# A change to a kernel

A Trainium2 kernel in raw Bass. Each change is traced through the code before it is run; then its result is given, and at the end why.

## The inputs

From the reference program:

~~~python
kernel_name = 'mk_flamingo_gated_d4_seqx_r8_5f686c'
~~~

The reference program's inputs, by name, type and shape:

~~~text
x: float32 [8, 128, 512]
ctx_4096: float32 [8, 128, 512]
mask_BxSxS2_bk0: bool [8, 128, 128]
g_xattn: float32 [4]
g_ffn: float32 [4]
L0_xattn_position_bias: float32 [32, 128, 128]
L0_xattn_ln_weight: float32 [512]
L0_xattn_w_q: float32 [4096, 512]
L0_xattn_w_k: float32 [4096, 512]
L0_xattn_w_v: float32 [4096, 512]
L0_xattn_w_out: float32 [512, 4096]
L0_ffn_W_base: float32 [512, 512]
L0_ffn_b_base: float32 [512]
L0_ffn_W_router: float32 [8, 512]
L0_ffn_A_stack: float32 [8, 16, 512]
L0_ffn_B_stack: float32 [8, 512, 16]
L1_xattn_Wq: float32 [1536, 512]
L1_xattn_Wk: float32 [384, 512]
L1_xattn_Wv: float32 [384, 512]
L1_xattn_Wo: float32 [512, 1536]
L1_ffn_W_base: float32 [512, 512]
L1_ffn_b_base: float32 [512]
L1_ffn_W_gate: float32 [8, 512]
L1_ffn_A: float32 [8, 16, 512]
L1_ffn_B: float32 [8, 512, 16]
L2_xattn_Wq: float32 [512, 512]
L2_xattn_bq: float32 [512]
L2_xattn_Wk: float32 [512, 512]
L2_xattn_bk: float32 [512]
L2_ffn_weight_q: int32 [512, 512]
L2_ffn_scale: float32 [512, 8]
L2_ffn_zp: float32 [512, 8]
L2_ffn_bias: float32 [512]
L3_xattn_Wq: float32 [512, 512]
L3_xattn_bq: float32 [512]
L3_xattn_Wk: float32 [512, 128]
L3_xattn_bk: float32 [128]
L3_xattn_Wv: float32 [512, 128]
L3_xattn_bv: float32 [128]
L3_xattn_Wo: float32 [512, 512]
L3_xattn_bo: float32 [512]
L3_ffn_w_gate: float32 [256, 512]
L3_ffn_s_wgate: float32 [256]
L3_ffn_w_up: float32 [256, 512]
L3_ffn_s_wup: float32 [256]
L3_ffn_w_down: float32 [512, 256]
L3_ffn_s_wdown: float32 [512]
L3_ffn_inv_gate: float32 [512]
L3_ffn_inv_up: float32 [512]
L3_ffn_inv_inter: float32 [256]
~~~

## The kernel

This version passes the check below. Parts that the changes do not touch are left out, as marked.

~~~python
from contextlib import ExitStack
import concourse.bass as bass
from concourse import mybir
F32 = mybir.dt.float32
F32R = mybir.dt.float32r
BF16 = mybir.dt.bfloat16
U8 = mybir.dt.uint8
U32 = mybir.dt.uint32
I32 = mybir.dt.int32
ALU = mybir.AluOpType
ACT = mybir.ActivationFunctionType
AX_X = mybir.AxisListType.X
P = 128
NB = 8
D = 512
# ... lines 16 to 22 left out
NHP = H0 // 2
# ... lines 24 to 40 left out
QK_UNITS, V_UNITS = 8, NB
UNITS_0 = QK_UNITS + V_UNITS
UNITS_2 = 2 * QK_UNITS + V_UNITS
UNITS_ALL = UNITS_0 + NHP // 2 * QK_UNITS + (NHP // 2 - 1) * (QK_UNITS + V_UNITS)
PASSES = ((0, 0), (0, 1), (1, 0))
def build(nc, A, out):
    with ExitStack() as ctx:
        sems = {}
        def S(name):
            if name not in sems:
                sems[name] = ctx.enter_context(nc.semaphore(name))
            return sems[name]
        def sb(stack, name, shape, dt=F32):
            return stack.enter_context(nc.sbuf_tensor(name, shape, dt))
        banks2 = [ctx.enter_context(nc.psum_tensor(f"banks{k}", [P, 2, 512], F32)) for k in range(4)]
        def bank(n):
            return banks2[n // 2][:, n % 2, :]
        x_res = sb(ctx, "x_res", [P, NB, D])
# ... lines 59 to 61 left out
        gates = sb(ctx, "gates", [P, 8])
        ln_w = sb(ctx, "ln_w", [P, DC])
        stat = sb(ctx, "stat", [P, NB, 6])
        mv = sb(ctx, "mv", [P, NB, 2])
        ve = sb(ctx, "ve", [P, NB])
        rstd = sb(ctx, "rstd", [P, NB])
        ctx_a = ExitStack()
        xT = [sb(ctx_a, f"xT{l}", [P, DC, NB * P], F32R) for l in range(2)]
        cT = [sb(ctx_a, f"cT{l}", [P, DC, NB * P], F32R) for l in range(2)]
# ... lines 71 to 76 stand in the diff
            low = sb(ctx_a, f"w_{m}1", [P, w_cols[m]], F32R)
            w_part[m] = [sb(ctx_a, f"w_{m}0", [P, w_cols[m]], F32R), low]
        qT = sb(ctx_a, "qT", [P, 2, 2, NB * P])
        kT = sb(ctx_a, "kT", [P, 2, 2, NB * P])
        vA = sb(ctx_a, "vA", [P, NB, 4 * P])
        ctx_w = ExitStack()
        xw_all = sb(ctx_w, "xw_all", [P, 4, DC, P])
        ctx_w.close()
        atT = [sb(ctx_a, f"atT{l}", [P, 2, NB * P], F32R) for l in range(2)]
        sA = sb(ctx_a, "sA", [P, 2, 4, P])
# ... lines 87 to 94 left out
        wq_, wk_, wv_, wo_ = by_chunk("q"), by_chunk("k"), by_chunk("v"), by_head("o")
        wq_first, wo_final = by_chunk("o"), by_head("q")
        c_raw = kT[:].rearrange("p a h t -> p (a h) t")
        mask_raw = sA[:].rearrange("p a b k -> p (a b k)").bitcast(U8)[:, 0:NB * P].rearrange(
            "p (b k) -> p b k", b=NB)
        xr = qT[:].rearrange("p a h t -> p (a h t)").rearrange("p (b d) -> p b d", d=D)
# ... lines 101 to 104 left out
        ctx_a.close()
        ctx_b = ExitStack()
        ctx_f = ExitStack()
        ffn = {}
        ctx_g = ExitStack()
        ffn["f0"] = dict(base=sb(ctx_g, "f0base", [P, DC, D]), ra=sb(ctx_g, "f0ra", [P, DC, NE + NE * RANK]),
# ... lines 111 to 120 left out
        ffn["f1"] = dict(base=sb(ctx_g, "f1base", [P, DC, D]), ra=sb(ctx_g, "f1ra", [P, DC, NE + NE * RANK]),
                         up=sb(ctx_g, "f1up", [P, D]))
# ... lines 123 to 133 left out
        ctx_g = ExitStack()
        tb = {"f0": sb(ctx_g, "tb_f0", [P, D])}
        ctx_g.close()
        k1_lo[2] = sb(ctx_b, "k1_part1_2", [HD1, 2, 2 * P], F32R)
        tb.update({k: sb(ctx_b, "tb_" + k, [P, D]) for k in ("f1", "f2", "x3")})
        ctx_g = ExitStack()
        xn = sb(ctx_g, "xn", [P, 2, D])
        ctx_g.close()
        pT1_lo = sb(ctx_b, "pT1_part1", [P, 2, G1 * P], F32R)
        ctx_g = ExitStack()
        xnT = sb(ctx_g, "xnT", [P, DC, PT2])
        xb = sb(ctx_g, "xb", [P, 2, D])
        ctx_g.close()
        ctx_g = ExitStack()
        cTpp = [sb(ctx_g, "cT_part0", [P, DC, PT2], F32R), cT_lo]
        ctx_g.close()
# ... lines 150 to 160 left out
        ctx_g = ExitStack()
        hs = sb(ctx_g, "hs", [P, 2, P])
        hsT = sb(ctx_g, "hsT", [P, 2, P])
        ctx_g.close()
        k1_lo[3] = sb(ctx_b, "k1_part1_3", [HD1, 2, 2 * P], F32R)
        nm = sb(ctx_b, "nm", [P, 3, 8])
# ... lines 167 to 175 stand in the diff
        wo1 = sb(ctx_1, "wo1", [P, NCH * KV1, D])
        ctx_x = ExitStack()
        wq1_raw = sb(ctx_x, "wq1_raw", [P, DC, H1 * HD1])
        ctx_x.close()
        q1 = sb(ctx_1, "q1", [HD1, 2, G1, PT2], F32R)
        at1 = sb(ctx_1, "at1", [P, NCH * KV1, PT2])
        p1 = sb(ctx_1, "p1", [P, 2, G1, 2 * P])
        ctx_x = ExitStack()
        wk1_raw = sb(ctx_x, "wk1_raw", [P, DC, KV1 * HD1])
        wv1_raw = sb(ctx_x, "wv1_raw", [P, DC, KV1 * HD1])
        ctx_x.close()
        k1 = sb(ctx_1, "k1", [HD1, KV1, 2, 2 * P], F32R)
        v1 = sb(ctx_1, "v1", [P, 2, 2, KV1 * HD1], F32R)
        ctx_1.close()
        ctx_2 = ExitStack()
        ctx_g = ExitStack()
# ... lines 192 to 194 left out
        ctx_g.close()
# ... lines 196 to 201 left out
        ctx_g = ExitStack()
        f1p = [sb(ctx_g, f"f1base_{l}", [P, DC, D], F32R) for l in range(2)]
        ctx_g.close()
        ctx_g = ExitStack()
        wg3 = sb(ctx_g, "wg3", [P, DC, 2 * I3])
        wd3 = sb(ctx_g, "wd3", [P, IC3, D])
        ctx_g.close()
# ... lines 209 to 222 left out
        ctx_x = ExitStack()
# ... lines 224 to 254 left out
        ctx_p.close()
        ctx_2.close()
        ctx_b.close()
        x_dram = A["x"].rearrange("b s d -> s b d")
        out_dram = out.rearrange("b s d -> s b d")
        def row(ap):
            return ap.rearrange("(a n) -> a n", a=1).to_broadcast([P, ap.shape[0]])
# ... lines 262 to 269 left out
        def pairs_split(eng, body, third, fourth, end):
            with eng.Fori(0, NPAIR - 2) as i:
                body(i, False)
            third()
            body(NPAIR - 2, False)
            fourth()
# ... lines 276 to 281 stand in the diff
            def load(slot, source):
                sp.dma_start(w_raw[slot][:], source).then_inc(S(f"w{slot}_ld"), 16)
            def load_bias(n, par):
                if not (isinstance(n, int) and n < 2):
                    sp.wait_ge(S("s_added"), 4 * (n - 1))
                sp.dma_start(pbias[:, par], A["pbias"][n].rearrange("h q k -> q h k")).then_inc(S(f"pb{par}_ld"), 16)
            load("k", A["w0k"][0])
            for c in range(DC):
                sp.dma_start(c_raw[:, c, :], A["ctxT"][:, c, :]).then_inc(S(f"c{c}_loaded"), 16)
            load("v", A["w0v"][0])
            for k in range(NPAIR):
                sp.dma_start(x_res[:, 2 * k:2 * k + 2, :], x_dram[:, 2 * k:2 * k + 2, :]).then_inc(S(f"x{k}_loaded"), 16)
            load("o", A["w0q"][0])
            for k, g in enumerate(("g_xattn", "g_ffn")):
                sp.dma_start(gates[:, 4 * k:4 * k + 4], row(A[g])).then_inc(S("g_loaded"), 16)
            sp.dma_start(ln_w[:], A["ln_w"]).then_inc(S("g_loaded"), 16)
            sp.dma_start(mask_raw, A["mask"].rearrange("b q k -> q b k")).then_inc(S("m_loaded"), 16)
            load_bias(0, 0)
            load_bias(1, 1)
            load("q", A["w0q"][1])
            sp.wait_ge(S("pj"), 4)
            load("k", A["w0k"][1])
            sp.wait_ge(S("pj"), UNITS_0)
            load("o", A["w0o"][0])
            def step(p, par, base):
                sp.wait_ge(S("pj"), base + 4)
                load("q", A["w0q"][p + 2])
                load_bias(p + 2, par)
                sp.wait_ge(S("pj"), base + 8)
                load("k", A["w0k"][p + 2])
                sp.wait_ge(S("o_done"), NB * (p + 1) + 1)
                load("o", A["w0o"][p + 1])
            with sp.Fori(0, (NHP - 2) // 2) as it:
                sp.wait_ge(S("pj"), UNITS_0 + UNITS_2 * it)
# ... lines 316 to 321 stand in the diff
                w = ffn[f]
                sp.dma_start(w["ra"][:, :, 0:NE], A[f + "r"]).then_inc(S("ffn_ld"), 16)
                sp.dma_start(w["ra"][:, :, NE:], A[f + "a"]).then_inc(S("ffn_ld"), 16)
                sp.dma_start(w["base"][:], A[f + "base"]).then_inc(S("ffn_ld"), 16)
                sp.dma_start(w["up"][:], A[f + "up"]).then_inc(S("ffn_ld"), 16)
            def load_ctx(i):
                sp.dma_start(cTp[:], A["ctxT"][:, :, bass.ds(i * PT2, PT2)]).then_inc(S("cT_ld"), 16)
            load_ffn("f0")
# ... lines 330 to 336 stand in the diff
            sp.dma_start(wq1_raw[:], A["wq1"]).then_inc(S("wq1_ld"), 16)
            for t, n in ((wk1_raw, "wk1"), (wv1_raw, "wv1")):
                sp.dma_start(t[:], A[n]).then_inc(S("wkv1_ld"), 16)
            sp.dma_start(wo1[:], A["wo1"]).then_inc(S("wo1_ld"), 16)
            def next_ctx(n, i):
                sp.wait_ge(S("cT_used"), n)
                load_ctx(i)
            with sp.Fori(1, NPAIR) as i:
                next_ctx(i, i)
            sp.wait_ge(S("x1_s"), NB * KV1)
            load_ffn("f1")
            sp.wait_ge(S("res"), NB * (L1X + 1))
            next_ctx(NPAIR, 0)
            for m in "kq":
                sp.dma_start(raw2[m][:], A[f"w{m}2"]).then_inc(S("wkq2_ld"), 16)
            for t, n in ((bq2, "bq2"), (bk2, "bk2")):
                sp.dma_start(t[:], A[n]).then_inc(S("wkq2_ld"), 16)
            sp.dma_start(ctk[:], A["ctx"][0:2].rearrange("b s d -> s b d")).then_inc(S("ctk_ld"), 16)
            sp.dma_start(w2q[:], A["w2q"]).then_inc(S("f2_ld"), 16)
            for c in range(DC):
                for h in range(2):
                    g = 2 * c + h
                    for t, n in ((sc2, "sc2"), (zp2, "zp2")):
                        sp.dma_start(t[h * NGROUP:(h + 1) * NGROUP, c, :],
                                     A[n][g:g + 1, :].to_broadcast([NGROUP, D])).then_inc(S("f2_ld"), 16)
            for t, n in ((wq3, "wq3"), (wk3, "wk3"), (wv3, "wv3"), (wo3, "wo3"), (bq3, "bq3"), (bk3, "bk3")):
                sp.dma_start(t[:], A[n]).then_inc(S("x3_ld"), 16)
            sp.dma_start(bv3[:], row(A["bv3"])).then_inc(S("x3_ld"), 16)
            def next_ctk(i):
                sp.wait_ge(S("res"), NB * L2X + 2 * i)
                sp.dma_start(ctk[:], A["ctx"][bass.ds(2 * i, 2)].rearrange("b s d -> s b d")).then_inc(S("ctk_ld"), 16)
# ... lines 368 to 373 left out
            sp.dma_start(wg3[:, :, 0:I3], A["wg3"]).then_inc(S("f3_ld"), 16)
            sp.dma_start(wg3[:, :, I3:], A["wu3"]).then_inc(S("f3_ld"), 16)
            sp.dma_start(wd3[:], A["wd3"]).then_inc(S("f3_ld"), 16)
            for t, n in ((inv3[:, 0], "invg"), (inv3[:, 1], "invu"), (invi[:], "invi"), (sgu3[:, 0], "sg3"),
                         (sgu3[:, 1], "su3"), (sd3[:], "sd3")):
                sp.dma_start(t, row(A[n])).then_inc(S("f3_ld"), 16)
# ... lines 380 to 382 left out
            with sp.Fori(0, NB) as b:
                sp.wait_ge(S("res"), NB * L3F + b + 1)
                sp.dma_start(out_dram[:, b, :], x_res[:, b, :]).then_inc(S("stored"), 16)
            sp.wait_ge(S("stored"), 16 * NB)
        @block.gpsimd
        def _(pool):
# ... lines 389 to 394 left out
            def split(slot, n):
                pool.wait_ge(S(f"w{slot}_hi"), n + 1)
                pool.tensor_tensor(w_part[slot][1][:], w_raw[slot][:], w_part[slot][0][:].bitcast(F32),
                                   ALU.subtract).then_inc(S(f"w{slot}_lo"), 1)
# ... lines 399 to 418 left out
            def add_bias(L, i, t, js=(0, 1)):
                for j in js:
                    pool.wait_ge(S("res"), NB * L + 2 * i + j - 1)
                    pool.tensor_tensor(xb[:, j, :], x_res[:, 2 * i + j, :], t[:], ALU.add).then_inc(S("xb_ready"), 1)
            rsqrt(0)
            pool.wait_ge(S("tb_ready"), 1)
# ... lines 425 to 468 left out
            pool.wait_ge(S("res"), NB * (L2X + 1))
# ... lines 470 to 481 left out
            def f3_smooth(n, j, w):
                pool.wait_ge(S("f3_xh"), 2 * n + j + 1)
                pool.tensor_tensor(xs[:, j, w, :], xh[:, j, :], inv3[:, w, :], ALU.mult).then_inc(S("f3_xs"), 1)
            pool.wait_ge(S("f3_ld"), 9 * 16)
            pool.wait_ge(S("tb_ready"), 2)
            def x3_pool(i, first, last):
                for u in range(U3):
                    pool.wait_ge(S("x3_rs"), U3 * i + u + 1)
                    pool.tensor_tensor(p3[:, u % 3, 0:4], p3[:, u % 3, 0:4],
                                       rs[:, u % 3, 0:4].unsqueeze(2).to_broadcast([P, 4, P]),
                                       ALU.mult).then_inc(S("x3_p0"), 1)
# ... lines 493 to 514 left out
            def f3_add(i):
                for j in range(2):
                    pool.wait_ge(S("f3_yd"), 2 * i + j + 2)
                    pool.tensor_tensor(x_res[:, 2 * i + j, :], x_res[:, 2 * i + j, :], yd[:, j, :], ALU.add).then_inc(S("res"), 1)
            pairs(pool, f3_add)
        @block.scalar
        def _(act):
            def context_chunk(c):
                act.wait_ge(S(f"c{c}_loaded"), 16)
                act.activation(cT[0][:, c, :], c_raw[:, c, :], ACT.Copy).then_inc(S("c_hi"), 1)
            def round_w(slot, n):
                act.wait_ge(S(f"w{slot}_ld"), 16 * (n + 1))
                act.activation(w_part[slot][0][:], w_raw[slot][:], ACT.Copy).then_inc(S(f"w{slot}_hi"), 1)
            def store_qk(t, par, u, src, done):
                act.wait_ge(S("pj"), done)
                h, half = u // 2, u % 2
                act.activation(t[:, par, h, half * 512:(half + 1) * 512], src, ACT.Copy).then_inc(S("pj_out"), 1)
            def store_v(b, src, done):
                act.wait_ge(S("pj"), done)
                act.activation(vA[:, b, :], src, ACT.Copy).then_inc(S("pj_out"), 1)
            def store_unit(base, par, u):
                if u < QK_UNITS:
                    store_qk(qT if u < 4 else kT, par, u % 4, bank(u % 2), base + u + 1)
                else:
                    store_v(u - QK_UNITS, bank(u % 2), base + u + 1)
            round_w("k", 0)
            for c in range(DC):
                context_chunk(c)
            round_w("v", 0)
            act.wait_ge(S("c_lo"), DC)
            for u in range(4):
                store_qk(kT, 0, u, bank(u), u + 1)
            round_w("o", 0)
            def rows_high(b):
                act.wait_ge(S("xw_ready"), b + 1)
                act.activation(xT[0][:, :, b * P:(b + 1) * P], xw[b % 4], ACT.Copy).then_inc(S("x_hi"), 1)
# ... lines 551 to 557 left out
            act.activation(gates[:], gates[:], ACT.Tanh).then_inc(S("gates_ready"), 1)
            round_w("q", 0)
            round_w("k", 1)
            act.wait_ge(S("xr_used"), NB)
            for u in range(4):
                store_qk(qT, 0, u, bank(u % 2), 4 + NB + u + 1)
            def exps(p, g):
                act.wait_ge(S("m_ready"), 4 * p + g + 1)
                for t in range(4):
                    e = act.activation(sA[:, g % 2, t, :], sA[:, g % 2, t, :], ACT.Exp, bias=nmA[:, g % 2, t:t + 1],
                                       scale=-1.0, accum_out=smA[:, g % 2, t:t + 1])
                e.then_inc(S("e_done"), 1)
            def store_pT(p, g):
# ... lines 571 to 579 stand in the diff
                exps(p, 0)
                unit(0)
                unit(1)
                round_w("o", p + 1)
                store_pT(p, 0)
                unit(2)
# ... lines 586 to 588 left out
                if ahead and par == 0:
                    round_w("v", quad)
# ... lines 591 to 595 left out
                if ahead:
                    round_w("q", p + 1)
# ... lines 598 to 603 left out
                if par == 1:
                    unit(8)
                store_at(p, 3)
                if par == 1:
                    unit(9)
                if ahead:
                    round_w("k", p + 2)
                if par == 1:
                    for u in range(10, QK_UNITS + V_UNITS):
                        unit(u)
# ... lines 614 to 619 stand in the diff
                store_pT(p, 1)
                store_at(p, 1)
# ... lines 622 to 628 stand in the diff
                head_pair(2 * it, 0, UNITS_0 + UNITS_2 * it, it + 1, True)
                head_pair(2 * it + 1, 1, UNITS_0 + UNITS_2 * it + QK_UNITS, None, True)
            head_pair(NHP - 2, 0, UNITS_ALL - QK_UNITS, None, False)
            last_pair(NHP - 1)
            def store_xnT(L, i):
                for j in range(2):
                    act.wait_ge(S("tr"), NB * (L - 1) + 2 * i + j + 1)
                    src, t = bank(j).rearrange("p (c t) -> p c t", c=DC), slice(j * P, (j + 1) * P)
                    if L in WHOLE:
                        act.activation(xnT[:, :, t], src, ACT.Copy).then_inc(S("xnT_ready"), 1)
                    if L in PARTS:
                        act.activation(xnTp[0][:, :, t], src, ACT.Copy).then_inc(S("xnT_hi"), 1)
            def high(part, raw, name):
                act.activation(part[:], raw, ACT.Copy).then_inc(S(name + "_hi"), 1)
# ... lines 643 to 647 left out
            def ffn_act(L):
                second = int(L == L1F)
                def body(i, last):
# ... lines 651 to 654 left out
                    for j in range(2):
                        act.wait_ge(S("ffn_hst"), NB * second + 2 * i + j + 1)
                        act.activation(hsT[:, j, :], bank(2 + j)[:, 256:256 + P], ACT.Copy).then_inc(S("ffn_hsT"), 1)
                    store_next(L, i, last)
                return body
            def x1_act(i, last):
                for c in range(NCH):
# ... lines 662 to 664 left out
                    act.activation(k1[c * BLK:(c + 1) * BLK, G1 - 1].rearrange("p b (s t) -> p b s t", s=2), src[HD1:P],
                                   ACT.Copy).then_inc(S("k1_ready"), 1)
# ... lines 667 to 682 left out
                def probsT(kv, b):
                    for t in range(2):
                        act.wait_ge(S("x1_tp"), 2 * (8 * i + 2 * kv + b) + t + 1)
                        act.activation(pT1[:, t, :], bank(t), ACT.Copy).then_inc(S("x1_pT_hi"), 1)
# ... lines 687 to 721 left out
            def x2_act(i, last):
# ... lines 723 to 727 left out
                for j in range(2):
                    act.wait_ge(S("x2_tp"), 2 * i + j + 1)
                    act.activation(pT2[:, j, :], bank(2 + j)[:, 0:P], ACT.Copy).then_inc(S("x2_pT"), 1)
# ... lines 731 to 766 left out
            def f3_input(i):
                for j in range(2):
                    for w in range(2):
                        act.wait_ge(S("f3_tr"), 4 * i + 2 * j + w + 1)
                        act.activation(qTs[:, w, :, j * P:(j + 1) * P], bank(2 * j + w).rearrange("p (c t) -> p c t", c=DC),
                                       ACT.Copy, bias=-ROUND).then_inc(S("f3_qT"), 1)
# ... lines 773 to 816 left out
        def _(pe):
            pe.sem_inc(S("o_done"), 1)
            pe.wait_ge(S("const_ready"), 1)
            def qk_unit(w, t, u, dst, free):
                pe.wait_ge(S("pj_out"), free)
                h, half, n = u // 2, u % 2, 0
# ... lines 823 to 827 left out
                mm.then_inc(S("pj"), 1)
            def v_unit(b, dst, free):
                pe.wait_ge(S("pj_out"), free)
# ... lines 831 to 835 left out
                mm.then_inc(S("pj"), 1)
            pe.wait_ge(S("wk_lo"), 1)
            for c in range(DC):
                pe.wait_ge(S("c_lo"), c + 1)
                for u in range(4):
                    h, half = u // 2, u % 2
# ... lines 842 to 845 left out
                    if c == DC - 1:
                        mm.then_inc(S("pj"), 1)
# ... lines 848 to 861 left out
            pe.wait_ge(S("wo_lo"), 1)
# ... lines 863 to 865 left out
            def head_pair(p, par, base, quad=None, hold=False, last=False):
                def proj_unit(u):
                    if u == 0:
                        pe.wait_ge(S("wq_lo"), p + 1)
                    if u == 4:
                        pe.wait_ge(S("wk_lo"), p + 2)
                    if u == QK_UNITS:
                        pe.wait_ge(S("wv_lo"), quad + 1)
                    if u < 4:
                        qk_unit(wq_, xT, u, bank(u % 2), base + u - 1)
                    elif u < QK_UNITS:
                        qk_unit(wk_, cT, u - 4, bank(u % 2), base + u - 1)
                    else:
                        v_unit(u - QK_UNITS, bank(u % 2), base + u - 1)
# ... lines 880 to 889 stand in the diff
                    for t in range(4):
                        mm = pe.transpose(bank(4)[:, t * P:(t + 1) * P], sA[:, g % 2, t, :], ident[:])
                    mm.then_inc(S("tp"), 1)
# ... lines 893 to 946 stand in the diff
                proj_unit(0)
                proj_unit(1)
                turn(0)
                proj_unit(2)
                attend(0)
# ... lines 952 to 963 left out
                if par == 1:
                    proj_unit(8)
                    attend(3)
                    for u in range(9, QK_UNITS + V_UNITS):
                        proj_unit(u)
                    wait_out(p, NB)
                    out_products(p, 0, NB)
                elif hold:
                    attend(3)
                else:
                    wait_out(p, NB // 2)
                    out_products(p, 0, 2)
                    attend(3)
                    out_products(p, 2, 4)
                    wait_out(p, NB)
                    out_products(p, 4, NB)
            with pe.Fori(0, (NHP - 2) // 2) as it:
# ... lines 981 to 1004 left out
            def ffn_pe(L, f):
                w, second = ffn[f], int(L == L1F)
                def body(i, last):
# ... lines 1008 to 1013 left out
                    for j in range(2):
                        pe.wait_ge(S("res"), NB * L + 2 * i + j - 1)
# ... lines 1016 to 1035 left out
            def x1_pe(i, last):
                wait_parts(L1X, i, 1)
                for s, t in ((1, xnTp), (0, cTpp)):
                    if s == 0:
                        pe.wait_ge(S("cT_lo"), i + 1)
                    for n in range(NCH):
                        if s == 1 and n == 2:
                            pe.wait_ge(S("res"), NB * L1X)
# ... lines 1044 to 1054 left out
                pe.wait_ge(S("res"), NB * L1X + 2 * i)
# ... lines 1056 to 1140 left out
            def x2_pe(i, last):
                turn_next(L2X, i, last)
                pe.wait_ge(S("k2_ready"), 4 * i + 4)
                pe.wait_ge(S("res"), NB * L2X + 2 * i)
                for half in range(2):
                    pe.wait_ge(S("q2_ready"), 2 * i + half + 1)
# ... lines 1147 to 1165 left out
            def f2_pe(i, last):
                for j in range(2):
                    wait_parts(L2F, i, j)
                    pe.wait_ge(S("res"), NB * L2F + 2 * i + j - 1)
# ... lines 1170 to 1188 left out
            def x3_pe(i, first, last):
# ... lines 1190 to 1196 left out
                def scores(u):
                    j, g = u // G3, u % G3
                    for half in range(2):
                        pe.matmul(banks2[2 - u % 2][:, half, :], q3[:, g, j * P:(j + 1) * P],
                                  kbd[:, j, 4 * half:4 * half + 4, :], start=True, stop=True).then_inc(S("x3_s"), 1)
                def turn(u):
                    for half in range(2):
                        pe.wait_ge(S(f"x3_p{half}"), U3 * i + u + 1)
# ... lines 1205 to 1207 left out
                def attend(u):
                    j, g = u // G3, u % G3
                    if g == 0:
                        pe.wait_ge(S("res"), NB * L3X + 2 * i + j - 1)
                    for half in range(2):
                        pe.wait_ge(S("x3_pT"), 2 * (U3 * i + u) + half + 1)
# ... lines 1214 to 1279 left out
            pe.wait_ge(S("res"), NB * L2X)
# ... lines 1281 to 1286 left out
            pe.wait_ge(S("res"), NB * L3X)
# ... lines 1288 to 1297 left out
            pe.wait_ge(S("res"), NB * L3F)
# ... lines 1299 to 1304 left out
        def _(dve):
            dve.sem_inc(S("at_lo"), 1)
            dve.sem_inc(S("o_added"), 2)
            for c in range(DC):
                dve.wait_ge(S("c_hi"), c + 1)
                dve.tensor_tensor(cT[1][:, c, :], c_raw[:, c, :], cT[0][:, c, :].bitcast(F32),
                                  ALU.subtract).then_inc(S("c_lo"), 1)
# ... lines 1312 to 1325 left out
            dve.scalar_tensor_tensor(out=ms[:], in0=ms[:], scalar=EPS, in1=ve[:], op0=ALU.add,
                                     op1=ALU.mult).then_inc(S("a_var"), 1)
            dve.wait_ge(S("a_rstd"), 1)
            for b in range(NB):
                dve.tensor_scalar(xr[:, b, :], x_res[:, b, :], mv[:, b, 0:1], rr[:, b:b + 1], ALU.subtract,
                                  ALU.mult).then_inc(S("xr_ready"), 1)
            dve.wait_ge(S("g_loaded"), 48)
            def x_lo(b):
                dve.wait_ge(S("x_hi"), b + 1)
                dve.tensor_tensor(xT[1][:, :, b * P:(b + 1) * P], xw[b % 4], xT[0][:, :, b * P:(b + 1) * P].bitcast(F32),
                                  ALU.subtract).then_inc(S("x_split"), 1)
            for b in range(NB):
# ... lines 1338 to 1340 left out
                dve.tensor_tensor(xw[b % 4], bank(4 + b % 2).rearrange("p (c t) -> p c t", c=DC),
                                  ln_w[:].unsqueeze(2).to_broadcast([P, DC, P]), ALU.mult).then_inc(S("xw_ready"), 1)
# ... lines 1343 to 1346 left out
            dve.tensor_scalar(madd[:], mask_raw, -1.0, BIG, ALU.add, ALU.mult)
            dve.wait_ge(S("a_rstd"), 2)
            for b in range(NB):
                dve.tensor_scalar(x_res[:, b, :], x_res[:, b, :], mv[:, b, 0:1], rstd[:, b:b + 1], ALU.subtract, ALU.mult)
            dve.drain()
            dve.wait_ge(S("wq_hi"), 1)
            dve.tensor_tensor(w_part["q"][1][:], w_raw["q"][:], w_part["q"][0][:].bitcast(F32),
                              ALU.subtract).then_inc(S("wq_lo"), 1)
            def ln_stats(b0, k=0, done="var_ready", j0=0):
                for j in range(j0, 2):
                    dve.bn_stats(stat[:, k + j, :], x_res[:, b0 + j, :])
                dve.drain()
                for j in range(2):
                    dve.bn_aggr(mv[:, k + j, :], stat[:, k + j, :])
                dve.drain()
                dve.tensor_scalar(ve[:, k:k + 2], mv[:, k:k + 2, 1], EPS, None, ALU.add).then_inc(S(done), 1)
            def ln_apply(n, b0):
                dve.wait_ge(S("rstd_ready"), n + 1)
                if not (isinstance(n, int) and n == 0):
                    dve.wait_ge(S("tr"), 2 * n)
                for j in range(2):
                    dve.tensor_scalar(xn[:, j, :], x_res[:, b0 + j, :], mv[:, j, 0:1], rstd[:, j:j + 1],
# ... lines 1369 to 1375 stand in the diff
                    dve.tensor_tensor(s, bank(2 + g % 2).rearrange("p (t k) -> p t k", t=4),
                                      pbias[:, par, h, :].unsqueeze(1).to_broadcast([P, 4, P]), ALU.add)\
                       .then_inc(S("s_added"), 1)
                    dve.drain()
                    for t in range(4):
                        e = dve.tensor_tensor_reduce(out=s[:, t, :], in0=s[:, t, :], in1=madd[:, 4 * hb + t, :], scale=-1.0,
                                                     scalar=0.1 * BIG, op0=ALU.add, op1=ALU.min,
                                                     accum_out=nmA[:, g % 2, t:t + 1])
                    e.then_inc(S("m_ready"), 1)
                def norm(g):
                    dve.wait_ge(S("e_done"), 4 * p + g + 1)
                    dve.tensor_scalar(rsA[:, g % 2], smA[:, g % 2], SUM_FLOOR, None, ALU.max)
                    dve.drain()
                    dve.reciprocal(rsA[:, g % 2], rsA[:, g % 2])
                    dve.drain()
                    for t in range(4):
                        e = dve.tensor_scalar(sA[:, g % 2, t, :], sA[:, g % 2, t, :], rsA[:, g % 2, t:t + 1], None, ALU.mult)
# ... lines 1393 to 1400 stand in the diff
                    dve.tensor_tensor(x_res[:, b, :], bank(6 + b % 2), x_res[:, b, :], ALU.add).then_inc(S("o_added"), 1)
# ... lines 1402 to 1451 stand in the diff
                    for g in range(1, 4):
                        scores(g)
                        norm(g)
                        rest(g - 1)
                    if par == 0 and not hold:
                        add_out(p, 0)
                        add_out(p, 1)
                        rest(3)
                        for b in range(2, NB):
# ... lines 1461 to 1478 stand in the diff
            def next_apply(L, i):
                ln_apply(NPAIR * (L - 1) + i + 1, 2 * i + 2 if not isinstance(i, int) else (2 * i + 2) % NB)
            def part_lo(L, i, j):
                if L in PARTS:
                    dve.wait_ge(S("xnT_hi"), NB * PARTS[L] + 2 * i + j + 1)
                    t = slice(j * P, (j + 1) * P)
                    dve.tensor_tensor(xnTp[1][:, :, t], bank(j).rearrange("p (c t) -> p c t", c=DC),
                                      xnTp[0][:, :, t].bitcast(F32), ALU.subtract).then_inc(S("xnT_lo"), 1)
# ... lines 1487 to 1489 left out
            def update(i, j, src, gate, add):
                dve.scalar_tensor_tensor(out=x_res[:, 2 * i + j, :], in0=src, scalar=gates[:, gate:gate + 1], in1=add,
                                         op0=ALU.mult, op1=ALU.add).then_inc(S("res"), 1)
            def ffn_dve(L, gate, scaling):
                second = int(L == L1F)
                def body(i, last):
# ... lines 1496 to 1508 left out
                    dve.tensor_scalar(tw[:, :, 2:3], e2[:], 1.0, None, ALU.add)
# ... lines 1510 to 1521 left out
                    for j in range(2):
                        dve.scalar_tensor_tensor(out=hs[:, j, :].rearrange("p (e r) -> p e r", e=NE),
                                                 in0=bank(2 + j)[:, NE:NE + P].rearrange("p (e r) -> p e r", e=NE),
                                                 scalar=scaling, in1=oh[:, j, 2, :].unsqueeze(2).to_broadcast([P, NE, RANK]),
                                                 op0=ALU.mult, op1=ALU.mult).then_inc(S("ffn_hs"), 1)
                    next_apply(L, i)
                    if last and L == L0F:
                        for n, (w, raw) in enumerate(((wk1, wk1_raw), (wv1, wv1_raw))):
                            dve.wait_ge(S("wkv1_hi"), n + 1)
                            dve.tensor_tensor(w[1][:], raw[:], w[0][:].bitcast(F32), ALU.subtract).then_inc(S("wkv1_lo"), 1)
# ... lines 1532 to 1540 left out
            def x1_dve(i, last):
# ... lines 1542 to 1553 left out
                for c in range(NCH):
# ... lines 1555 to 1558 left out
                    dve.tensor_tensor(by_set(k1_lo[G1 - 1][t]), src[HD1:P], by_set(k1[t, G1 - 1].bitcast(F32)),
                                      ALU.subtract).then_inc(S("k1_lo"), 1)
                queries_lo(0, 0, 2)
                queries_lo(0, 2, NCH)
                for s in range(2):
                    for b in range(2):
# ... lines 1565 to 1567 left out
                        dve.tensor_tensor(v1_lo[b][:, s, :], bank(2 + 2 * b + s)[:, 0:KV1 * HD1], v1[:, b, s, :].bitcast(F32),
                                          ALU.subtract).then_inc(S("v1_ready"), 1)
# ... lines 1570 to 1611 left out
            def x2_keys(i):
                for c in range(DC):
                    if c % 2 == 0:
                        dve.wait_ge(S("k2_mm"), 2 * i + c // 2 + 1)
                    dve.tensor_scalar(k2[:, c, :], bank(4 + c // 2)[:, (c % 2) * PT2:(c % 2 + 1) * PT2], bk2[:, c:c + 1], None,
                                      ALU.add).then_inc(S("k2_ready"), 1)
            def x2_dve(i, last):
# ... lines 1619 to 1621 left out
                for j in range(2):
                    dve.wait_ge(S("x2_e"), 2 * i + j + 1)
                    recip_scale(j, 1)
                    dve.tensor_scalar(p2[:, j, :], p2[:, j, :], rs[:, j, 0:1], None, ALU.mult).then_inc(S("x2_p"), 1)
# ... lines 1626 to 1651 left out
            def f3_apply(i):
                dve.wait_ge(S("f3_rstd"), i + 1)
                for j in range(2):
                    dve.tensor_scalar(xh[:, j, :], x_res[:, 2 * i + j, :], mv[:, 2 + j, 0:1], rstd[:, 2 + j:3 + j],
                                      ALU.subtract, ALU.mult).then_inc(S("f3_xh"), 1)
# ... lines 1657 to 1665 left out
            def x3_dve(i, first, last):
                dve.wait_ge(S("kv3_mm"), 2 * i + 1)
                for j in range(2):
                    dve.scalar_tensor_tensor(out=kbd[:, j], in0=bank(4)[:, j * P:(j + 1) * P].unsqueeze(1).to_broadcast([P, KV3, P]),
                                             scalar=bk3[:, 0:1], in1=kmask[:].rearrange("p o h -> p (o h)").unsqueeze(2)
                                             .to_broadcast([P, KV3, P]),
                                             op0=ALU.add, op1=ALU.mult).then_inc(S("kv3_ready"), 1)
                dve.wait_ge(S("kv3_mm"), 2 * i + 2)
                for j in range(2):
                    dve.tensor_tensor(vbd[:, j, :].rearrange("p (h n) -> p h n", n=KV3_ROW)[:, :, 0:HD3],
                                      bank(5)[:, j * P:(j + 1) * P].rearrange("p (h n) -> p h n", n=HD3),
                                      bv3[:].rearrange("p (h n) -> p h n", n=HD3), ALU.add).then_inc(S("kv3_ready"), 1)
# ... lines 1678 to 1686 left out
                def sums(u, h):
# ... lines 1688 to 1692 left out
                    else:
                        dve.drain()
                        dve.tensor_tensor(p3[:, u % 3, k], p3[:, u % 3, k], rs[:, u % 3, k].unsqueeze(2).to_broadcast([P, 4, P]),
                                          ALU.mult).then_inc(S("x3_p1"), 1)
# ... lines 1697 to 1767 left out
            def f3_swiglu(i):
# ... lines 1769 to 1775 left out
                dve.tensor_tensor(it_[:], ih[:], invi[:].unsqueeze(1).to_broadcast([P, 2, I3]), ALU.mult)
                dve.drain()
                dve.tensor_reduce(ami[:], it_[:], AX_X, ALU.max, apply_absolute_value=True)
            def f3_quantise(i):
                scales(isc[:, i], iri[:], ami[:])
                for j in range(2):
                    dve.tensor_scalar(iq[:, j, :], it_[:, j, :], iri[:, j:j + 1], ROUND, ALU.mult, ALU.add)
# ... lines 1783 to 1786 left out
            def f3_products(i):
                for j in range(2):
                    if not (isinstance(i, int) and i == 0):
                        dve.wait_ge(S("res"), NB * L3F + 2 * i + j - 1)
                    dve.wait_ge(S("f3_out"), 2 * i + j + 1)
                    dve.scalar_tensor_tensor(out=yd[:, j, :], in0=bank(6 + j), scalar=isc[:, i, j:j + 1], in1=sd3[:],
                                             op0=ALU.mult, op1=ALU.mult).then_inc(S("f3_yd"), 1)
# ... lines 1794 to 1797 left out
            dve.tensor_scalar(bq2[:], bq2[:], float(D) ** -0.5, None, ALU.mult).then_inc(S("bias_scaled"), 1)
            dve.wait_ge(S("f2_ld"), 16 * (1 + 4 * DC))
            for c in range(DC):
                dve.tensor_tensor(zp2[:, c, :], w2q[:, c, :], zp2[:, c, :], ALU.subtract)
            dve.drain()
            for c in range(DC):
                dve.tensor_tensor(zp2[:, c, :], zp2[:, c, :], sc2[:, c, :], ALU.mult)
            dve.drain().then_inc(S("w2_ready"), 1)
            next_stats(0)
            next_apply(L2X, 0)
            x2_keys(0)
            pairs_split(dve, x2_dve, nothing, nothing, nothing)
            pairs_split(dve, f2_dve, nothing, nothing, nothing)
            dve.wait_ge(S("x3_ld"), 7 * 16)
            dve.wait_ge(S("x_again"), 32)
            dve.tensor_scalar(tb["x3"][:], tb["x3"][:], gates[:, 3:4], None, ALU.mult).then_inc(S("tb_ready"), 1)
            dve.wait_ge(S("kmask_ready"), 1)
            dve.tensor_scalar(bq3[:], bq3[:], float(HD3) ** -0.5, None, ALU.mult).then_inc(S("bias_scaled"), 1)
            dve.wait_ge(S("f3_ld"), 9 * 16)
            dve.tensor_scalar(sd3[:], sd3[:], gates[:, 7:8], None, ALU.mult)
            x3_dve(0, True, False)
            with dve.Fori(1, NPAIR - 1) as i:
                x3_dve(i, False, False)
            x3_dve(NPAIR - 1, False, True)
            dve.drain()
            ln_stats(NB - 2, 2, "f3_var")
# ... lines 1824 to 1848 left out
    I = {k: np.asarray(v) for k, v in inputs.items()}
# ... lines 1850 to 1899 left out
~~~

## The check

Each version is built for the chip and then run in the instruction-level simulator with its race detector on. The run must end, and the outputs must be finite and agree with the reference within bounds. A version can fail by a data race, a semaphore race, a deadlock, NaN or inf, wrong values, a read of memory that it has not written, or a refusal by the build. The simulator fills memory that was never written with NaN and refuses most reads of bytes that still belong to an earlier tile. The race detector takes semaphore waits and drains, with what follows from them, as order. Queue order serves between TensorE's matmuls and transposes, except in the row-tile case below; on another engine it does not order a compute instruction's write after an earlier compute instruction's read, whatever the distance. It also counts as data races, when nothing orders them, two engines on one PSUM bank and 32-partition quadrant, reads included; two matmuls from different row tiles of one tiling mode into one bank and quadrant; and two Pool instructions in which different Q7 cores both read or both write the same 16 partitions, the cores being counted from each operand's start partition. A wait on an engine's compute instruction covers its earlier compute instructions. Most reads of SBUF or PSUM bytes last written under another tensor's name are refused, padding included.

## Change 1, to the kernel above

~~~diff
--- before.py
+++ after.py
@@ -71,6 +71,10 @@
         w_cols = {"q": 1024, "k": 1024, "v": 2048, "o": 1024}
         w_raw, w_part = {}, {}
         for m in "kqvo":
+            if m == "v":
+                ctx_x = ExitStack()
+                x_raw = sb(ctx_x, "x_raw", [P, NB, D])
+                ctx_x.close()
             ctx_w = ExitStack()
             w_raw[m] = sb(ctx_w, f"w_raw_{m}", [P, w_cols[m]])
             ctx_w.close()
@@ -167,9 +171,6 @@
         sm = sb(ctx_b, "sm", [P, 3, 8])
         rs = sb(ctx_b, "rs", [P, 3, 8])
         ctx_1 = ExitStack()
-        ctx_x = ExitStack()
-        x_raw = sb(ctx_x, "x_raw", [P, NB, D])
-        ctx_x.close()
         wq1 = [sb(ctx_1, f"wq1_{l}", [P, DC, H1 * HD1], F32R) for l in range(2)]
         wk1 = [sb(ctx_1, f"wk1_{l}", [P, DC, KV1 * HD1], F32R) for l in range(2)]
         wv1 = [sb(ctx_1, f"wv1_{l}", [P, DC, KV1 * HD1], F32R) for l in range(2)]
@@ -276,6 +277,9 @@
             body(NPAIR - 1, True)
             end()
         nothing = lambda: None
+        def head_half(p, g):
+            return (g % 2, g // 2) if isinstance(p, int) and p == NHP - 1 else (g // 2, g % 2)
+        LAST_BANKS = ((6, 7, 0, 1), (0, 1, 6, 7))
         block = ctx.enter_context(nc.Block())
         @block.sync
         def _(sp):
@@ -316,6 +320,8 @@
                 load("v", A["w0v"][it + 1])
                 step(2 * it, 0, UNITS_0 + UNITS_2 * it)
                 step(2 * it + 1, 1, UNITS_0 + UNITS_2 * it + QK_UNITS)
+            sp.wait_ge(S("pj"), UNITS_ALL - QK_UNITS)
+            sp.dma_start(x_raw[:], x_dram).then_inc(S("x_again"), 16)
             sp.wait_ge(S("pj"), UNITS_ALL - 4)
             load("q", A["w0o"][NHP - 1])
             def load_ffn(f):
@@ -330,7 +336,6 @@
             for k in ("f0", "f1", "f2"):
                 sp.dma_start(tb[k][:], row(A["b_" + k])).then_inc(S("tb_ld"), 16)
             sp.wait_ge(S("pj"), UNITS_ALL)
-            sp.dma_start(x_raw[:], x_dram).then_inc(S("x_again"), 16)
             load_ctx(0)
             sp.dma_start(tb["x3"][:], row(A["b_x3"])).then_inc(S("x_again"), 16)
             sp.wait_ge(S("res"), NB)
@@ -571,9 +576,9 @@
                 act.wait_ge(S("tp"), 4 * p + g + 1)
                 act.activation(pTA[:, g % 2, :], bank(4), ACT.Copy).then_inc(S("pT_ready"), 1)
             def store_at(p, g):
+                h, half = head_half(p, g)
                 act.wait_ge(S("pv"), 4 * p + g + 1)
-                act.activation(atT[0][:, g // 2, (g % 2) * 512:(g % 2 + 1) * 512], bank(5), ACT.Copy)\
-                   .then_inc(S("at_hi"), 1)
+                act.activation(atT[0][:, h, half * 512:(half + 1) * 512], bank(5), ACT.Copy).then_inc(S("at_hi"), 1)
             def head_pair(p, par, base, quad, ahead):
                 def unit(u):
                     store_unit(base, 1 - par, u)
@@ -614,6 +619,7 @@
             def last_pair(p):
                 exps(p, 0)
                 exps(p, 1)
+                round_w("q", NHP - 1)
                 store_pT(p, 0)
                 exps(p, 2)
                 store_at(p, 0)
@@ -622,7 +628,6 @@
                 store_pT(p, 2)
                 exps(p, 3)
                 store_at(p, 2)
-                round_w("q", NHP - 1)
                 store_pT(p, 3)
                 store_at(p, 3)
             with act.Fori(0, (NHP - 2) // 2) as it:
@@ -880,10 +885,11 @@
                 def scores(g):
                     if g == 2:
                         pe.wait_ge(S("pj_out"), base)
+                    h, half = head_half(p, g)
                     for t in range(4):
-                        b = 4 * (g % 2) + t
-                        mm = pe.matmul(bank(2 + g % 2)[:, t * P:(t + 1) * P], qT[:, par, g // 2, b * P:(b + 1) * P],
-                                       kT[:, par, g // 2, b * P:(b + 1) * P], start=True, stop=True)
+                        b = 4 * half + t
+                        mm = pe.matmul(bank(2 + g % 2)[:, t * P:(t + 1) * P], qT[:, par, h, b * P:(b + 1) * P],
+                                       kT[:, par, h, b * P:(b + 1) * P], start=True, stop=True)
                     mm.then_inc(S("s_done"), 1)
                 def turn(g):
                     pe.wait_ge(S("p_ready"), 4 * p + g + 1)
@@ -893,54 +899,68 @@
                 def attend(g):
                     pe.wait_ge(S("pT_ready"), 4 * p + g + 1)
                     pe.wait_ge(S("at_lo"), 4 * p + g + 1)
+                    h, half = head_half(p, g)
                     for t in range(4):
-                        b = 4 * (g % 2) + t
-                        mm = pe.matmul(bank(5)[:, t * P:(t + 1) * P], vA[:, b, (2 * par + g // 2) * P:(2 * par + g // 2 + 1) * P],
+                        b = 4 * half + t
+                        mm = pe.matmul(bank(5)[:, t * P:(t + 1) * P], vA[:, b, (2 * par + h) * P:(2 * par + h + 1) * P],
                                        pTA[:, g % 2, t * P:(t + 1) * P], start=True, stop=True)
                     mm.then_inc(S("pv"), 1)
+                def out_block(p, b, w, dst):
+                    n = 0
+                    for h in range(2):
+                        for l, r in PASSES:
+                            mm = pe.matmul(dst, atT[l][:, h, b * P:(b + 1) * P], w[r][:, h, :], start=n == 0, stop=n == 5)
+                            n += 1
+                    mm.then_inc(S("o_done"), 1)
                 def out_products(p, b0, b1):
-                    w = wo_final if isinstance(p, int) and p == NHP - 1 else wo_
                     for b in range(b0, b1):
-                        if isinstance(p, int) and p == NHP - 1 and b >= 2:
-                            pe.wait_ge(S("res"), b - 1)
+                        pe.wait_ge(S("o_added"), NB * p + b + 1)
+                        out_block(p, b, wo_, bank(6 + b % 2))
+                def out_late(b0, b1):
+                    for b in range(b0, b1):
+                        if b >= 4:
+                            pe.wait_ge(S("o_added"), NB * (NHP - 2) + b - 1)
+                        elif b >= 2:
+                            pe.wait_ge(S("pj_out"), UNITS_ALL)
                         else:
-                            pe.wait_ge(S("o_added"), NB * p + b + 1)
-                        n = 0
-                        for h in range(2):
-                            for l, r in PASSES:
-                                mm = pe.matmul(bank(6 + b % 2), atT[l][:, h, b * P:(b + 1) * P], w[r][:, h, :],
-                                               start=n == 0, stop=n == 5)
-                                n += 1
-                        mm.then_inc(S("o_done"), 1)
+                            pe.wait_ge(S("o_added"), NB * (NHP - 2) + 2)
+                        out_block(NHP - 2, b, wo_, bank(LAST_BANKS[0][b % 4]))
+                def out_last(b0, b1):
+                    for b in range(b0, b1):
+                        if b >= 4:
+                            pe.wait_ge(S("res"), b - 3)
+                        elif b < 2:
+                            pe.wait_ge(S("o_added"), NB * (NHP - 2) + 2 + b + 7)
+                        out_block(NHP - 1, b, wo_final, bank(LAST_BANKS[1][b % 4]))
                 def wait_out(p, n):
                     pe.wait_ge(S("at_lo"), 4 * p + (5 if n == NB else 4))
-                    if isinstance(p, int) and p == NHP - 1:
-                        pe.wait_ge(S("wq_lo"), NHP)
-                    else:
-                        pe.wait_ge(S("wo_lo"), p + 2)
+                    pe.wait_ge(S("wo_lo"), p + 2)
                 pe.wait_ge(S("pj_out"), base - 2)
                 if last:
                     scores(0)
                     scores(1)
                     wait_out(p - 1, NB)
-                    out_products(p - 1, 0, 3)
+                    out_late(0, 4)
                     turn(0)
                     scores(2)
-                    out_products(p - 1, 3, 4)
+                    out_late(4, 6)
                     attend(0)
                     turn(1)
-                    out_products(p - 1, 4, 6)
                     scores(3)
-                    out_products(p - 1, 6, NB)
+                    out_late(6, 7)
                     attend(1)
                     turn(2)
+                    out_late(7, 8)
                     attend(2)
+                    pe.wait_ge(S("at_lo"), 4 * p + 3)
+                    pe.wait_ge(S("wq_lo"), NHP)
+                    out_last(0, 2)
                     turn(3)
+                    out_last(2, 3)
                     attend(3)
-                    wait_out(p, NB // 2)
-                    out_products(p, 0, NB // 2)
-                    wait_out(p, NB)
-                    out_products(p, NB // 2, NB)
+                    out_last(3, 4)
+                    pe.wait_ge(S("at_lo"), 4 * p + 5)
+                    out_last(4, NB)
                     return
                 scores(0)
                 scores(1)
@@ -1369,7 +1389,7 @@
                                       ALU.subtract, ALU.mult).then_inc(S("xn_ready"), 1)
             def head_pair(p, par, it, hold=False, last=False):
                 def scores(g):
-                    s, h, hb = sA[:, g % 2], g // 2, g % 2
+                    s, (h, hb) = sA[:, g % 2], head_half(p, g)
                     if g == 0:
                         dve.wait_ge(S(f"pb{par}_ld"), 16 * (it + 1))
                     dve.wait_ge(S("s_done"), 4 * p + g + 1)
@@ -1393,8 +1413,9 @@
                     e.then_inc(S("p_ready"), 1)
                 def rest(g):
                     dve.wait_ge(S("at_hi"), 4 * p + g + 1)
-                    at = slice((g % 2) * 512, (g % 2 + 1) * 512)
-                    dve.tensor_tensor(atT[1][:, g // 2, at], bank(5), atT[0][:, g // 2, at].bitcast(F32), ALU.subtract)\
+                    h, half = head_half(p, g)
+                    at = slice(half * 512, (half + 1) * 512)
+                    dve.tensor_tensor(atT[1][:, h, at], bank(5), atT[0][:, h, at].bitcast(F32), ALU.subtract)\
                        .then_inc(S("at_lo"), 1)
                 def add_out(p, b):
                     dve.wait_ge(S("o_done"), NB * p + b + 2)
@@ -1402,50 +1423,46 @@
                 def begin_sum(b):
                     dve.scalar_tensor_tensor(out=x_res[:, b, :], in0=x_res[:, b, :], scalar=gates[:, 0:1],
                                              in1=x_raw[:, b, :], op0=ALU.mult, op1=ALU.add)
-                def end_sum(b):
-                    dve.wait_ge(S("o_done"), NB * p + b + 2)
-                    dve.scalar_tensor_tensor(out=x_res[:, b, :], in0=bank(6 + b % 2), scalar=gates[:, 0:1],
-                                             in1=x_res[:, b, :], op0=ALU.mult, op1=ALU.add).then_inc(S("res"), 1)
+                def add_gated(n, b):
+                    dve.wait_ge(S("o_done"), NB * (NHP - 2 + n) + b + 2)
+                    return dve.scalar_tensor_tensor(out=x_res[:, b, :], in0=bank(LAST_BANKS[n][b % 4]), scalar=gates[:, 0:1],
+                                                    in1=x_res[:, b, :], op0=ALU.mult, op1=ALU.add)
+                def add_late(b0, b1):
+                    for b in range(b0, b1):
+                        add_gated(0, b).then_inc(S("o_added"), 1)
+                def end_sum(b0, b1):
+                    for b in range(b0, b1):
+                        add_gated(1, b).then_inc(S("res"), 1)
                 if last:
                     scores(0)
                     scores(1)
-                    add_out(p - 1, 0)
                     norm(0)
-                    add_out(p - 1, 1)
+                    add_late(0, 1)
                     norm(1)
-                    add_out(p - 1, 2)
+                    add_late(1, 3)
                     scores(2)
-                    add_out(p - 1, 3)
+                    add_late(3, 4)
                     rest(0)
-                    add_out(p - 1, 4)
                     norm(2)
-                    add_out(p - 1, 5)
                     scores(3)
-                    add_out(p - 1, 6)
-                    add_out(p - 1, 7)
+                    add_late(4, 5)
                     rest(1)
-                    dve.wait_ge(S("x_again"), 32)
-                    begin_sum(0)
-                    begin_sum(1)
+                    add_late(5, 7)
                     norm(3)
                     rest(2)
-                    begin_sum(2)
-                    begin_sum(3)
+                    add_late(7, 8)
+                    end_sum(0, 2)
+                    dve.drain()
+                    ln_stats(0)
                     rest(3)
-                    begin_sum(4)
-                    begin_sum(5)
-                    dve.drain()
-                    end_sum(0)
-                    end_sum(1)
-                    begin_sum(6)
-                    begin_sum(7)
-                    dve.drain()
-                    for b in range(2, NB):
-                        end_sum(b)
-                        if b == 3:
-                            ln_stats(0)
-                        if b == 5:
-                            ln_apply(0, 0)
+                    end_sum(2, 6)
+                    ln_apply(0, 0)
+                    end_sum(6, NB)
+                    dve.wait_ge(S("tb_ld"), 48)
+                    dve.wait_ge(S("x_again"), 32)
+                    for k, g in (("f0", 4), ("f1", 5), ("f2", 6)):
+                        e = dve.tensor_scalar(tb[k][:], tb[k][:], gates[:, g:g + 1], None, ALU.mult)
+                    e.then_inc(S("tb_ready"), 1)
                 else:
                     scores(0)
                     norm(0)
@@ -1461,18 +1478,18 @@
                             add_out(p, b)
                     else:
                         rest(3)
-                        if not hold:
+                        if hold:
+                            dve.wait_ge(S("gates_ready"), 1)
+                            dve.wait_ge(S("x_again"), 16)
+                            for b in range(NB):
+                                begin_sum(b)
+                        else:
                             for b in range(NB):
                                 add_out(p, b)
             with dve.Fori(0, (NHP - 2) // 2) as it:
                 head_pair(2 * it, 0, it)
                 head_pair(2 * it + 1, 1, it)
             head_pair(NHP - 2, 0, (NHP - 2) // 2, hold=True)
-            dve.wait_ge(S("gates_ready"), 1)
-            dve.wait_ge(S("tb_ld"), 48)
-            for k, g in (("f0", 4), ("f1", 5), ("f2", 6)):
-                e = dve.tensor_scalar(tb[k][:], tb[k][:], gates[:, g:g + 1], None, ALU.mult)
-            e.then_inc(S("tb_ready"), 1)
             head_pair(NHP - 1, 1, (NHP - 2) // 2, last=True)
             def next_stats(i):
                 ln_stats(2 * i + 2 if not isinstance(i, int) else (2 * i + 2) % NB)
~~~

### Trace

1. Hunks in order.
 - `x_raw` ([P, NB, D], 16 KiB per partition) moves into `ctx_a`, at the start address of the "v" weights, and leaves `ctx_1`.
 - `head_half` and `LAST_BANKS` are added (banks 6, 7, 0, 1).
 - SP issues the `x_raw` DMA after `pj >= UNITS_ALL - QK_UNITS`. It is removed from after `pj >= UNITS_ALL`. Semaphore `x_again`.
 - ACT `store_at` indexes through `head_half`; `round_w("q", NHP - 1)` moves earlier.
 - PE `scores` and `attend` index through `head_half`. `out_late` and `out_last` use four banks with waits on `o_added`, `pj_out` and `res`. The last pair is reordered.
 - DVE `scores` and `rest` are reindexed, `add_gated` and `add_late` are new, `end_sum` is rewritten, and the last pair is reordered.
 - `begin_sum` moves into the `hold` pair behind `x_again >= 16`. The `tb` scaling moves to the end of the last pair.

2. Space and aliasing. `w_raw_v` is opened and closed, so `w_v1` starts where it did, followed by `w_v0`. Each is 2048*4 = 8 KiB, so `x_raw` at 16 KiB covers exactly `w_v1` and `w_v0`. Closing `ctx_x` restores the address, so nothing shifts. In `ctx_1` the removed block was also closed, so `wq1` stays in place.

3. Is "v" still being read when the DMA lands? With NHP = 4 as an example, UNITS_0 = 16, UNITS_2 = 24 and UNITS_ALL = 48. The loop ends at pj = 40 = `UNITS_ALL - QK_UNITS`. The last V units belong to the par 1 pair of the loop and raise `pj` by then. `head_pair(NHP - 2, 0, ..., None, False)` has no `round_w("v", ...)`, since `ahead` is False. PE waits for `wv_lo` before the V units, so the writers of both halves are behind `pj` too. This closes.

4. Does another tensor land on `x_raw` before `begin_sum` reads it? `load("q", ...)` goes to the "q" area, which is allocated before "v". `wq1_raw` waits for `res >= NB`, raised by DVE after `begin_sum`. The addresses of `cTp` and of part of `ctx_b` depend on lines left out, so the overlap with those cannot be formed.

5. Banks and counts of the last pair. `o_added` starts at 2 and holds 2 + NB*(NHP-2) on entry.
 - Late b=0,1 use banks 6,7 and wait for that value. b=2,3 use banks 0,1 and wait for `pj_out >= UNITS_ALL`, so ACT has finished reading them.
 - b=4 waits for entry + 1, which is `add_late` of 0, the reader of bank 6. b=7 waits for entry + 4, the reader of bank 1.
 - `out_last` b=0 uses bank 0, last filled by late 6, and waits for entry + 7, the seventh add, b=6. b=1 waits for entry + 8. b=2,3 use banks 6,7, whose late blocks 4,5 were added earlier.
 - b=4 waits for `res >= 1`, b=7 for `res >= 4`. The bank reuse closes.

6. `atT` reuse. In the last pair g=0,1,2,3 map to (h, half) = (0,0), (1,0), (0,1), (1,1). `attend(0)` comes after `out_late(4, 6)`, so blocks 0 to 3 of the older pair are consumed before ACT overwrites half 0. `attend(2)` comes after `out_late(7, 8)`, which frees half 1. ACT waits for `pv`, and the earlier TensorE reads are covered by that. `out_last(0, 2)` needs groups 0 and 1 and waits for `at_lo >= 4p + 3` (initial 1, plus 4p, plus 2). `out_last(4, NB)` waits for 4p + 5. Both agree.

7. Is there a cycle? PE's `out_last(0, 2)` needs `add_late(7, 8)`, which DVE reaches after `norm(3)` and `rest(2)`. `norm(3)` needs ACT's `exps(p, 3)`, behind `store_pT(p, 2)`, which needs `turn(2)`. `rest(2)` needs `attend(2)`. PE issues both before `out_last`. DVE's `add_late(4, 5)` before `rest(1)` needs late block 4, which precedes `attend(0)`. `round_w("q", NHP - 1)` on ACT waits for the load behind `pj >= UNITS_ALL - 4`, already passed by PE. No cycle is found.

8. DVE neighbours. `begin_sum(b)` writes `x_res`, and `add_late` reads it only after the drain in `scores(0)`. `add_late(7)` and `end_sum(7)` have a drain in `ln_stats(0)` between them. `end_sum(0, 2)` is followed by `dve.drain()` before `bn_stats`. The `tb` scaling waits for `tb_ld >= 48`, the sum of its three loads. These close.

9. The new wait on `x_again`. SP now runs:
 `sp.dma_start(x_raw[:], x_dram).then_inc(S("x_again"), 16)`
 then `pj >= UNITS_ALL - 4`, `load("q", ...)`, the ffn and `tb` loads, `pj >= UNITS_ALL`, `load_ctx(0)`, and
 `sp.dma_start(tb["x3"][:], row(A["b_x3"])).then_inc(S("x_again"), 16)`.
 DVE has `dve.wait_ge(S("x_again"), 16)` in the `hold` pair, followed by reads of `x_raw`. Can the second DMA supply part of that 16?

10. For the second DMA to be excluded, its issue would have to follow either the completion of the first or the DVE wait. SP waits only for `pj`, raised by PE, and nothing on PE waits for `x_again` before that. The DVE wait stands after `rest(3)` of pair NHP-2. `rest(3)` needs `attend(3)`, which comes after PE's last projection unit of this pair: with `hold`, the printed branch runs `attend(3)` at the end. So `pj` reaches UNITS_ALL without the DVE wait, and SP may issue the `tb["x3"]` DMA before DVE arrives there.

11. Does the common SP queue order the two? The Trainium skill's DMA page says completion is not FIFO per issuing engine, and that two DMAs in flight sharing one semaphore let a wait pass on the later one's early engine increments. If `x_raw` has posted 10 of its 16 and `tb["x3"]` posts 6, the value is 16 while part of `x_raw` is missing. Program distance and the smaller size of the second DMA supply no order.

12. The old waits took the whole total: `x_again >= 32` with two increments of 16. `tb_ld >= 48`, `g_loaded >= 48` and `f3_ld >= 9 * 16` likewise take sums, and `c{c}_loaded` and `x{k}_loaded` are separate semaphores. The slot loads that use a running threshold wait on `pj` behind the consumer of the earlier load. The intermediate threshold on `x_again` has no such link. The later `x_again >= 32` comes after `begin_sum` and does not protect it.

13. Weighing. Banks, `atT` reuse, `x_raw` over the "v" weights and the issue order close on the printed lines. What remains is the wait `x_again >= 16`, which increments of two unordered DMAs can meet. It follows from the dependency structure on every schedule. The exposed read of `x_raw` in `begin_sum` is its consequence, so a data race is second. The forecast is a semaphore race on `x_again`.

Verdict before the run: it fails with a semaphore race (chance of passing: 7 in 100).

### Result

The version failed with a semaphore race.

~~~text
SemaphoreRace: DVE (I-6787) waits for semaphore $119 x_again >= 16, which can be met by SP (I-158) (incremented it to 16) and also by SP (I-170) (incremented it to 32): on hardware the wait may pass after either.
~~~

## Trying a fix

Steps 9 to 12 found it: DVE I-6787 waits for `x_again` >= 16, which SP I-158 (`x_raw`) or I-170 (`tb["x3"]`) can meet. For the threshold of 16 on this semaphore, the second increment must follow the completed first or the DVE wait. An SP wait before I-170 supplies that and keeps both totals of 32.

~~~diff
--- before.py
+++ after.py
@@ -338,4 +338,5 @@
             sp.wait_ge(S("pj"), UNITS_ALL)
             load_ctx(0)
+            sp.wait_ge(S("x_again"), 16)
             sp.dma_start(tb["x3"][:], row(A["b_x3"])).then_inc(S("x_again"), 16)
             sp.wait_ge(S("res"), NB)
~~~

Only the `x_raw` DMA can meet the new SP wait, so every increment from `tb["x3"]` follows the completed first load and DVE's threshold becomes unambiguous. The awaited DMA was issued earlier on SP behind `pj` alone, so no cycle arises. The remaining risk is an overlap of `x_raw` with `cTp` or `ctx_b` tensors in left-out lines, which the semaphore race may have hidden. Chance of passing: 82 in 100.

The patched version passed the check.

The run confirms that the SP wait removes the reported race and that no second fault stops the check; the patched version was not run on a chip. It cures the fault and keeps the change, giving up only the overlap of the `tb["x3"]` load with `x_raw`. "behind `pj` alone" holds for the nearest wait: `step` also has `sp.wait_ge(S("o_done"), NB * (p + 1) + 1)`, and `load_bias` waits on `s_added`. A semaphore of its own for one load would serve too, if the waits for 32 on `x_again` were changed to match.

## Why change 1 failed

For DMAs on one semaphore, an increment that a wait did not count is safe only if it is ordered after that wait or after the increments that the wait counted. The Trainium skill's DMA page gives the mechanism: DMAs in flight on one semaphore can fill each other's count. Before the change, both waits on `x_again` took the total, 32, so no subset could meet them. A chip could be harmed by the failing version too; it was not run there.

The trace in hindsight. Steps 9 to 11 decided it, and step 12 rightly added that the old waits took all 32. Recounted: with NHP = 4, 16 + 16 + 16 = 48 and 16 + 24 = 40; the entry value of `o_added` puts late `b=4` at entry + 1 and `out_last` `b=0` at entry + 7. Step 12 names only `pj` for the slot loads, which is too narrow: in `step`, `load("o", A["w0o"][p + 1])` also stands behind `sp.wait_ge(S("o_done"), NB * (p + 1) + 1)`. The forecast does not rest on that. Step 4 left the overlap of `x_raw` with `cTp` and part of `ctx_b` open because of left-out lines; the patched version has the same placement and passed, which settles it for the simulator only. The data race that step 13 ranked second would follow from the same fault, and the patched version removes its cause.

To carry over. When a change adds an earlier wait for part of a DMA semaphore's total, check that every later DMA incrementing that semaphore is issued only after that wait or after the earlier DMA's completion; a shared issuing queue does not give this.
